# A change to a kernel

A Trainium2 kernel in Tile. Each change is traced through the code before it is run; then its result is given, and at the end why.

## The inputs

From the reference program:

~~~python
kernel_name = 'mk_conv_preact_d2_conv_nhwc64_970ad4'
~~~

The reference program's inputs, by name, type and shape:

~~~text
x: float32 [1, 512, 512, 64]
L0_conv_src_mask: int32 [1, 512]
L0_conv_norm_scale: float32 [64]
L0_conv_norm_bias: float32 [64]
L0_conv_Wl: float32 [64, 128]
L0_conv_bl: float32 [128]
L0_conv_Wr: float32 [64, 128]
L0_conv_br: float32 [128]
L0_conv_Wlg: float32 [64, 128]
L0_conv_blg: float32 [128]
L0_conv_Wrg: float32 [64, 128]
L0_conv_brg: float32 [128]
L0_conv_Wog: float32 [64, 128]
L0_conv_bog: float32 [128]
L0_conv_out_norm_scale: float32 [128]
L0_conv_out_norm_bias: float32 [128]
L0_conv_Wo: float32 [128, 64]
L0_conv_bo: float32 [64]
L1_conv_src_mask: int32 [1, 512]
L1_conv_norm_scale: float32 [64]
L1_conv_norm_bias: float32 [64]
L1_conv_Wl: float32 [64, 128]
L1_conv_bl: float32 [128]
L1_conv_Wr: float32 [64, 128]
L1_conv_br: float32 [128]
L1_conv_Wlg: float32 [64, 128]
L1_conv_blg: float32 [128]
L1_conv_Wrg: float32 [64, 128]
L1_conv_brg: float32 [128]
L1_conv_Wog: float32 [64, 128]
L1_conv_bog: float32 [128]
L1_conv_out_norm_scale: float32 [128]
L1_conv_out_norm_bias: float32 [128]
L1_conv_Wo: float32 [128, 64]
L1_conv_bo: float32 [64]
~~~

## The kernel

This version passes the check below.

~~~python
from contextlib import ExitStack
import concourse.bass as bass
import concourse.tile as tile
from concourse import mybir
from concourse._compat import with_exitstack
from concourse.masks import make_identity
F32 = mybir.dt.float32
I32 = mybir.dt.int32
AF = mybir.ActivationFunctionType
ALU = mybir.AluOpType
AX = mybir.AxisListType
PSUM = bass.MemoryType.PSUM
DRAM = bass.MemoryType.DRAM
P = 128
WIN = 4
NEAR = 2 * WIN + 1
S = 64
R4 = 4
JC = 128
JW = 24
JU = 8
NU = JC // JU
SUB = 4
LATE = 4
STEP = P - 2 * WIN
AW = S + 3 * WIN
HB = 8
HA = 8
NA = 4
NB = 32
GN_EPS = 1e-5
LN_EPS = 1e-6
_NAMES = [
    "src_mask", "norm_scale", "norm_bias", "Wl", "bl", "Wr", "br", "Wlg", "blg", "Wrg", "brg",
    "Wog", "bog", "out_norm_scale", "out_norm_bias", "Wo", "bo",
]
def col(v: bass.AP) -> bass.AP:
    return v.rearrange("(p o) -> p o", o=1)
def row(v: bass.AP) -> bass.AP:
    return v.rearrange("(o n) -> o n", o=1)
def mid(v: bass.AP, n: int) -> bass.AP:
    p, c = v.shape
    return v.unsqueeze(1).broadcast_to([p, n, c])
def last(v: bass.AP, n: int) -> bass.AP:
    p, c = v.shape
    return v.unsqueeze(2).broadcast_to([p, c, n])
class Chunk:
    def __init__(self, c: int, n: int):
        per = n // JC
        whole = (n // STEP) * per
        self.c, self.odd = c, c % 2
        self.b, cc = divmod(c, per) if c < whole else (n // STEP, 0)
        self.row = STEP * self.b
        self.tail = c == whole
        rows = n - self.row
        self.place = (JC - JW) * self.odd
        if self.tail:
            self.groups = [(self.row, JC * q) for q in range(P // rows)]
            spans = [(q * rows // R4, WIN // R4, rows // R4) for q in range(P // rows)]
        else:
            self.groups = [(self.row + 32 * r, JC * cc) for r in range(4)]
            spans = [(0, WIN // R4 if self.b else 0, (P - WIN) // R4)]
        self.rows = rows if self.tail else P
        self.wide = R4 * sum(hi - lo for _, lo, hi in spans)
        self.at = self.place + (JC - self.wide) * self.odd
        subs = [(k + self.odd) % SUB for k in range(SUB)]
        self.subs = subs
        self.steps = [(s, g) for s in subs for g in range(4)]
        if self.odd:
            self.steps[-4:] = [(0, g) for g in (3, 2, 0, 1)]
        self.units, col = [], self.at
        for q, (base, lo, hi) in enumerate(spans):
            i = lo
            while i < hi:
                ni = 1 if col % JU or i + 1 == hi else 2
                self.units.append((col, ni, base + i, R4 * i, q if self.tail else cc))
                col += ni * R4
                i += ni
        first = self.place + (JC - JW if not self.odd else 0)
        def turn(u):
            if self.tail:
                return 0
            if not self.odd:
                return 0 if u[1] == 1 else 1 if u[0] >= first else 2
            return 3 if JC <= u[0] < JC + JU else 0
        self.units.sort(key=lambda u: (turn(u), u[0]))
@with_exitstack
def tile_two_banded_layers(
    ctx: ExitStack,
    tc: tile.TileContext,
    x: bass.AP,
    layers: list,
    out: bass.AP,
):
    nc = tc.nc
    _, L, _, D = x.shape
    H = layers[0]["Wl"].shape[1]
    x, out = x[0], out[0]
    G = D // 2
    chunks = [Chunk(c, L) for c in range(L // STEP * (L // JC) + 1)]
    n_blocks = chunks[-1].b + 1
    const = ctx.enter_context(tc.tile_pool(name="const", bufs=1))
    sm = ctx.enter_context(tc.tile_pool(name="sm", bufs=2))
    dram = ctx.enter_context(tc.tile_pool(name="dram", bufs=1, space=DRAM))
    ps2 = ctx.enter_context(tc.tile_pool(name="ps2", bufs=2, space=PSUM))
    first = ctx.enter_context(ExitStack())
    ps = first.enter_context(tc.tile_pool(name="ps", bufs=3, space=PSUM))
    psa = first.enter_context(tc.tile_pool(name="psa", bufs=1, space=PSUM))
    mid_x = dram.tile([L, L, D], F32, name="mid_x")
    left_of = dram.tile([n_blocks, P, H * AW], F32, name="left_of")
    ident = const.tile([P, P], F32, name="ident")
    make_identity(nc, ident)
    same = const.tile([P, D], F32, name="same")
    nc.vector.tensor_tensor(same, ident[:, :D], ident[:, D:], ALU.add)
    pair = const.tile([P, G], F32, name="pair")
    nc.vector.tensor_reduce(pair, same.rearrange("p (g t) -> p g t", t=2), AX.X, ALU.add)
    nc.vector.tensor_scalar(
        same.rearrange("p (g t) -> p g t", t=2), last(pair, 2), 1.0 / (2.0 * L * L), None, ALU.mult
    )
    def one_bank():
        return ps.tile([P, 512], F32, tag="ps", name="bank")
    def two_banks():
        return ps2.tile([P, 1024], F32, tag="ps2", name="banks")
    def rsqrt(o: bass.AP, v: bass.AP, vec=nc.vector, e=nc.vector):
        p, n = v.shape
        t, u = (
            sm.tile([P, 3 * NB], F32, tag=f"rsqrt{i}", name="rsqrt", bufs=1)[:p, :n]
            for i in range(2)
        )
        vec.tensor_scalar(
            o.bitcast(I32), v.bitcast(I32), -0.5, float(0x5F3759DF), ALU.mult, ALU.add
        )
        e.tensor_tensor(t, o, o, ALU.mult)
        e.tensor_tensor(t, t, v, ALU.mult)
        e.tensor_scalar(u, t, -10.0 / 3.0, None, ALU.add)
        e.tensor_tensor(t, t, u, ALU.mult)
        e.tensor_scalar(t, t, 5.0, None, ALU.add)
        e.tensor_tensor(o, o, t, ALU.mult)
        e.tensor_tensor(t, o, o, ALU.mult)
        e.tensor_tensor(t, t, v, ALU.mult)
        e.tensor_scalar(t, t, -27.0 / 1024.0, 0.5625, ALU.mult, ALU.add)
        e.tensor_tensor(o, o, t, ALU.mult)
    PARTS = (
        ("right", 2 * H), ("left", 2 * H), ("gate", H), ("Wo", D), ("ob", 1), ("add", 2 * D),
        ("m", L // JC), ("m2", L // JC), ("near", NEAR * R4),
    )
    n_pack = sum(n for _, n in PARTS)
    def views(pack: bass.AP) -> dict:
        r, at = {}, 0
        for nm, n in PARTS:
            r[nm] = pack[:, at : at + n]
            at += n
        return r
    def runs(n0: int, n1: int):
        n = n0
        while n < n1:
            r, k = divmod(n, NEAR)
            m = min(NEAR - k, n1 - n)
            yield n - n0, r, k, m
            n += m
    def strided(v: bass.AP, at: int, *dims) -> bass.AP:
        return bass.AP(tensor=v.tensor, offset=v.offset + at, ap=[list(d) for d in dims])
    def fetch_layer(i: int, w: dict, tmp) -> dict:
        def new(nm: str, shape: list, dt=F32):
            f[nm] = tmp.tile(shape, dt, name=f"{nm}_{i}")
            return f[nm]
        f = {}
        load = nc.scalar.dma_start
        new("raw", [P, 5 * H])
        new("ns", [P, 1])
        new("nb", [P, 1])
        for e in range(2):
            part = slice(e * D, (e + 1) * D)
            for n, nm in enumerate(("r", "rg", "l", "lg", "og")):
                load(f["raw"][part, n * H : (n + 1) * H], w[f"W{nm}"])
            load(f["ns"][part], col(w["norm_scale"]))
            load(f["nb"][part], col(w["norm_bias"]))
        new("brow", [1, 5 * H])
        for n, nm in enumerate(("r", "rg", "l", "lg", "og")):
            load(f["brow"][:, n * H : (n + 1) * H], row(w[f"b{nm}"]))
        load(new("osc", [H, 1]), col(w["out_norm_scale"]))
        load(new("obr", [H, 1]), col(w["out_norm_bias"]))
        load(new("wo", [H, D]), w["Wo"])
        load(new("bo", [1, D]), row(w["bo"]))
        load(new("mi", [1, L], I32), w["src_mask"])
        load(new("mq", [P, R4], I32), w["src_mask"][0].rearrange("(q r) -> q r", r=R4))
        nc.gpsimd.memset(new("ci", [P, R4, NEAR], I32), 0)
        load(f["ci"][1 : P - 1], strided(w["src_mask"], R4 - WIN, (R4, P - 2), (1, R4), (1, NEAR)))
        m = w["src_mask"]
        for r in range(R4):
            load(f["ci"][:1, r, WIN - r :], m[:, : NEAR - WIN + r])
            load(f["ci"][P - 1 :, r, : NEAR - 1 - r], m[:, L - NEAR + 1 + r :])
        return f
    def solve_layer(i: int, f: dict, r: dict, tmp, half: bass.AP):
        raw, brow = f["raw"], f["brow"]
        nc.vector.tensor_scalar(brow, brow, 1.0 / D, None, ALU.mult)
        hb = tmp.tile([P, P], F32, tag="hb", name=f"hb{i}")
        nc.vector.tensor_scalar(hb, half, f["nb"], None, ALU.mult)
        aug = tmp.tile([P, 5 * H], F32, tag="aug", name=f"aug{i}")
        nc.vector.tensor_scalar(aug, raw, f["ns"], None, ALU.mult)
        for nm, lo, hi in (("right", 0, 2), ("left", 2, 4), ("gate", 4, 5)):
            lo, hi = lo * H, hi * H
            pm = one_bank()[:, : hi - lo]
            nc.tensor.matmul(pm, lhsT=half, rhs=aug[:, lo:hi], start=True, stop=True)
            pb = one_bank()[:, : hi - lo]
            nc.tensor.matmul(pb, lhsT=hb, rhs=raw[:, lo:hi], start=True, stop=False)
            nc.tensor.matmul(pb, lhsT=ones_row, rhs=brow[:, lo:hi], start=False, stop=True)
            nc.vector.tensor_tensor(r[nm], aug[:, lo:hi], pm, ALU.subtract)
            nc.vector.tensor_tensor(r[nm], r[nm], pb, ALU.add)
        osc = f["osc"]
        tiny = tmp.tile([H, 1], F32, tag="tiny", name=f"tiny{i}")
        nc.vector.tensor_tensor(tiny, osc, osc, ALU.mult)
        nc.vector.tensor_scalar(tiny, tiny, 1e-37, None, ALU.is_lt)
        keep_os = tmp.tile([H, 1], F32, tag="keep_os", name=f"keep_os{i}")
        nc.vector.tensor_scalar(keep_os, tiny, -1.0, 1.0, ALU.mult, ALU.add)
        nc.vector.tensor_tensor(osc, osc, keep_os, ALU.mult)
        nc.vector.tensor_scalar(tiny, tiny, 1e-18, None, ALU.mult)
        nc.vector.tensor_tensor(osc, osc, tiny, ALU.add)
        inv = tmp.tile([H, 1], F32, tag="inv", name=f"inv{i}")
        nc.vector.reciprocal(inv, osc)
        nc.vector.tensor_tensor(r["ob"], f["obr"], inv, ALU.mult)
        nc.vector.tensor_scalar(r["Wo"], f["wo"], osc, None, ALU.mult)
        pb = one_bank()
        nc.tensor.matmul(pb[:, :D], lhsT=ones_row, rhs=f["bo"], start=True, stop=True)
        add = r["add"].rearrange("p (t c) -> p t c", c=D)
        nc.vector.tensor_copy(add[:, 0, :], pb[:, :D])
        mf = tmp.tile([1, L], F32, tag="mf", name=f"mf{i}")
        nc.vector.tensor_copy(mf, f["mi"])
        pm = one_bank()
        mt = tmp.tile([1, L], F32, tag="mt", name=f"mt{i}")
        nc.vector.tensor_copy(
            mt.rearrange("o (n t k) -> o n t k", t=2, k=2),
            mf.rearrange("o (n k t) -> o n t k", t=2, k=2),
        )
        for q in range(L // JC):
            nc.tensor.matmul(
                pm[:, q : q + 1], lhsT=mt[:, q * JC : (q + 1) * JC], rhs=ones_row[:, :1],
                start=True, stop=True,
            )
        nc.vector.tensor_copy(r["m"], pm[:, : L // JC])
        nc.vector.tensor_tensor(r["m2"], r["m"], r["m"], ALU.mult)
        nc.vector.tensor_scalar(r["m2"], r["m2"], 1.0 / H, None, ALU.mult)
        nc.vector.tensor_copy(r["near"].rearrange("p (r k) -> p r k", k=NEAR), f["ci"])
        mq = tmp.tile([P, R4], F32, tag="mqf", name=f"mqf{i}")
        nc.vector.tensor_copy(mq, f["mq"])
        nc.vector.tensor_tensor(mq, mq, mq, ALU.mult)
        near = r["near"].rearrange("p (r k) -> p r k", k=NEAR)
        nc.vector.tensor_tensor(near, near, last(mq, NEAR), ALU.mult)
    def shifted(i: int, r: dict, tmp):
        add = r["add"].rearrange("p (t c) -> p t c", c=D)
        if i == 0:
            bias = tmp.tile([P, G], F32, name="bias")
            nc.vector.tensor_reduce(
                bias, add[:, 0, :].rearrange("p (g t) -> p g t", t=2), AX.X, ALU.add
            )
            nc.vector.scalar_tensor_tensor(bias, bias, 0.5, total, ALU.mult, ALU.add)
            spread(shift, bias)
        op = ALU.add if i else ALU.subtract
        nc.vector.tensor_tensor(add[:, 0, :], add[:, 0, :], shift, op)
        nc.vector.tensor_copy(add[:, 1, :], add[:, 0, :])
    def spread(o: bass.AP, v: bass.AP):
        nc.vector.tensor_copy(o.rearrange("p (g t) -> p g t", t=2), last(v, 2))
    ga = const.tile([P, D], F32, name="ga")
    gb = const.tile([P, D], F32, name="gb")
    def group_affine(mean: bass.AP, var: bass.AP, pool):
        ve = pool.tile([P, D], F32, name="g_ve")
        nc.vector.tensor_scalar(ve, var, GN_EPS, None, ALU.add)
        rsqrt(ga, ve)
        nc.vector.scalar_tensor_tensor(gb, mean, -1.0, ga, ALU.mult, ALU.mult)
    def input_stats(meanwhile):
        flat = x.rearrange("h w c -> (h w) c").rearrange("(p n) c -> p n c", p=P)
        per = L * L // P
        nt = min(128, per)
        n_t = per // nt
        with tc.tile_pool(name="gnx", bufs=3) as gx, tc.tile_pool(name="gns", bufs=1) as gs:
            st = gs.tile([P, G, n_t, 6], F32, name="gn_st")
            for t in range(n_t):
                xt = gx.tile([P, nt, D], F32, name="gn_x")
                en.sync.dma_start(xt, flat[:, t * nt : (t + 1) * nt, :])
                for g in range(G):
                    en.vector.bn_stats(st[:, g, t, :], xt[:, :, 2 * g : 2 * g + 2])
                meanwhile(t)
            parts = st.rearrange("p g t (s k) -> p g (t s) k", k=3)
            nm = 2 * n_t
            mean = gs.tile([P, G], F32, name="gn_mean")
            own = gs.tile([P, G], F32, name="gn_own")
            between = gs.tile([P, G], F32, name="gn_between")
            off = gs.tile([P, G, nm], F32, name="gn_off")
            nc.vector.tensor_reduce(mean, parts[:, :, :, 1], AX.X, ALU.add)
            nc.vector.tensor_scalar(mean, mean, 1.0 / nm, None, ALU.mult)
            nc.vector.tensor_tensor(off, parts[:, :, :, 1], last(mean, nm), ALU.subtract)
            nc.vector.tensor_reduce(own, parts[:, :, :, 2], AX.X, ALU.add)
            nc.vector.tensor_tensor(off, off, off, ALU.mult)
            nc.vector.tensor_reduce(between, off, AX.X, ALU.add)
            nc.vector.scalar_tensor_tensor(own, own, 1.0 / nt, between, ALU.mult, ALU.add)
            pm = one_bank()
            nc.tensor.matmul(pm[:, :G], lhsT=all_ones, rhs=mean, start=True, stop=True)
            tot = total
            nc.vector.tensor_scalar(tot, pm[:, :G], 1.0 / P, None, ALU.mult)
            dev = gs.tile([P, G], F32, name="gn_dev")
            nc.vector.tensor_tensor(dev, mean, tot, ALU.subtract)
            nc.vector.tensor_tensor(dev, dev, dev, ALU.mult)
            nc.vector.scalar_tensor_tensor(dev, own, 1.0 / nm, dev, ALU.mult, ALU.add)
            pv = one_bank()
            nc.tensor.matmul(pv[:, :G], lhsT=all_ones, rhs=dev, start=True, stop=True)
            var = gs.tile([P, G], F32, name="gn_var")
            nc.vector.tensor_scalar(var, pv[:, :G], 1.0 / P, None, ALU.mult)
            mc = gs.tile([P, D], F32, name="gn_mc")
            vc = gs.tile([P, D], F32, name="gn_vc")
            spread(mc, tot)
            spread(vc, var)
            group_affine(mc, vc, gs)
    pack = const.tile([P, n_pack], F32, name="pack")
    spare = dram.tile([P, n_pack], F32, name="spare")
    w = views(pack)
    class InOrder:
        def __init__(self, engine):
            self.engine = engine
        def __getattr__(self, name: str):
            f = getattr(self.engine, name)
            return lambda *a, **k: tc.keep_in_program_order(f(*a, **k))
    class en:
        tensor, vector, scalar, gpsimd, sync = map(
            InOrder, (nc.tensor, nc.vector, nc.scalar, nc.gpsimd, nc.sync)
        )
    zp = ctx.enter_context(tc.tile_pool(name="zp", bufs=12))
    class Unit:
        def __init__(self, at: int, group: tuple = None, s: int = 0, r: int = 0, near=None):
            self.at, self.group, self.s, self.r, self.near = at, group, s, r, near
    def load(src: bass.AP, u: Unit):
        u.z = zp.tile([P, JU, D], F32, tag="z", name="z")
        if u.near is None:
            i, j = u.group
            en.sync.dma_start(
                u.z.rearrange("p j c -> p (j c)"),
                strided(
                    src, (i * L + j + 32 * u.s) * D, (L * D, 32), (JU * D, 4), (1, JU * D)
                ),
            )
            return
        spans = [(0, u.near, u.near + JU)]
        if u.near + JU > NEAR * R4:
            spans = [(o, u.near, u.near + R4) for o in range(0, JU, R4)]
        for o0, n0, n1 in spans:
            for o, r, k, m in runs(n0, n1):
                z = u.z[:, o0 + o : o0 + o + m, :].rearrange("q m c -> q (m c)")
                at, q0, q1 = r * (L + 1) + k - WIN, 0, P
                pieces = []
                if r == 0 and k < WIN:
                    q0, g = 1, min(m, WIN - k)
                    pieces = [(0, 0, g, 0), (0, g, m, at + g)]
                if r == R4 - 1 and k + m > WIN + 1:
                    q1, g = P - 1, max(0, WIN + 1 - k)
                    end = (P - 1) * R4 * (L + 1) + at
                    pieces = [(P - 1, 0, g, end), (P - 1, g, m, L * L - m)]
                en.sync.dma_start(
                    z[q0:q1],
                    strided(
                        src, (q0 * R4 * (L + 1) + at) * D, (R4 * (L + 1) * D, q1 - q0), (1, m * D)
                    ),
                )
                for q, g0, g1, a in pieces:
                    if g0 < g1:
                        en.sync.dma_start(
                            z[q : q + 1, g0 * D : g1 * D],
                            strided(src, a * D, (D, 1), (1, (g1 - g0) * D)),
                        )
    def affine(u: Unit, engine):
        engine.tensor_tensor(u.z, u.z, mid(ga, JU), ALU.mult)
        engine.tensor_tensor(u.z, u.z, mid(gb, JU), ALU.add)
    def inner_stats(u: Unit, st: bass.AP, k: int):
        en.vector.bn_stats(st[:, k, :], u.z[:, 2 * k : 2 * k + 2, :].rearrange("p t c -> p c t"))
    def inner_norm(u: Unit):
        z = u.z.rearrange("p (k t) c -> p k t c", t=2)
        m = u.mean.unsqueeze(3).broadcast_to([P, JU // 2, 2, D])
        en.gpsimd.tensor_tensor(z, z, m, ALU.subtract)
        en.gpsimd.tensor_tensor(u.z, u.z, last(u.rs, D), ALU.mult)
    def transposed(u: Unit):
        if u.near is None and u.at > NU:
            u.pt = [two_banks().rearrange("c (n x) -> c n x", n=2)[:, :, : JU // 2 * S]]
            halves = [u.pt[0][:, n] for n in range(2)]
        else:
            halves = [one_bank()[:, : JU // 2 * S] for n in range(2)]
            u.pt = [h.unsqueeze(1) for h in halves]
        for k in range(JU // 2):
            for n in range(2):
                part = slice(n * S, (n + 1) * S)
                o = halves[n][:, k * S : (k + 1) * S]
                if u.near is None:
                    o = halves[n].rearrange("c (i k g) -> c k i g", i=16, k=4)[:, k]
                en.tensor.transpose(
                    o, u.z[part, 2 * k : 2 * k + 2, :].rearrange("p j c -> p (j c)"),
                    ident[part, part],
                )
    def kept(u: Unit):
        if u.near is None:
            if u.r == 0:
                zT[u.at // 4] = ztp.tile([P, 4, 512], F32, tag="zT", name="zT")
            u.t = zT[u.at // 4][:, u.r]
            to = u.t.rearrange("c (n x) -> c n x", n=2)
        else:
            u.t = ztg.tile([P, 512], F32, tag="zg", name="zn")
            to = u.t.rearrange("c (k n p) -> c n k p", n=2, p=S)
        for n, pt in enumerate(u.pt):
            v = pt if u.near is None else pt.rearrange("c n (k p) -> c n k p", p=S)
            en.scalar.activation(to[:, n : n + pt.shape[1]], v, AF.Identity, bias=1.0)
        if u.near is None:
            en.sync.dma_start(later[u.at // NU][:, u.s, u.r * 512 : (u.r + 1) * 512], u.t)
    def projected(of, q: int, w: bass.AP):
        pr = two_banks().rearrange("p (e k h) -> p e k h", e=2, k=2)
        for k in range(2):
            for e in range(2):
                part = slice(e * D, (e + 1) * D)
                en.tensor.matmul(
                    pr[:, e, k, :], lhsT=of(part, 2 * q + k), rhs=w[part], start=True, stop=True
                )
        return pr
    class Right:
        def __init__(self, n: int, g: int, at: int):
            self.n, self.g, self.at = n, g, at
    def right(u: Right, q: int, w: dict):
        t = zT[u.n].rearrange("c r (i k g) -> c k g (r i)", k=4, g=4)
        pr = projected(lambda part, k: t[part, k, u.g], q, w["right"])
        pr = pr.rearrange("p e k h -> p (e k) h")
        sg = wk.tile([P, 4, H], F32, tag="sg", name="sg", bufs=2)
        en.scalar.activation(sg, pr[:, :, H:], AF.Sigmoid)
        en.vector.tensor_tensor(
            RO[:, :, u.at + 4 * q : u.at + 4 * q + 4, :],
            pr[:, :, :H].rearrange("p j (h t) -> p h j t", t=2),
            sg.rearrange("p j (h t) -> p h j t", t=2), ALU.mult,
        )
    def left(u: Unit, q: int, w: dict):
        n0 = u.near + 4 * q
        pr = projected(
            lambda part, k: u.t[part].rearrange("c (k p) -> c k p", p=P)[:, k], q, w["left"]
        )
        sg = wk.tile([P, 4, H], F32, tag="sg", name="sg", bufs=2)
        en.scalar.activation(sg, pr.rearrange("p e k h -> p (e k) h")[:, :, H:], AF.Sigmoid)
        sg = sg.rearrange("p (e k) h -> p e k h", e=2)
        near = w["near"][:, n0 : n0 + 4].rearrange("p (k e) -> p e k", e=2).unsqueeze(3)
        en.gpsimd.tensor_tensor(sg, sg, near.broadcast_to([P, 2, 2, H]), ALU.mult)
        side = RO[:, :, JC + 32 : JC + 32 + NEAR * R4 // 2 * 2, :].rearrange("p h j t -> p h (j t)")
        side = side.rearrange("p h (t n) -> p h t n", t=2)
        for e in range(2):
            en.vector.tensor_tensor(
                side[:, :, :, n0 + e : n0 + 4 : 2].rearrange("p h t k -> p k h t"),
                pr[:, e, :, :H].rearrange("p k (h t) -> p k h t", t=2),
                sg[:, e].rearrange("p k (h t) -> p k h t", t=2), ALU.mult,
            )
        for r in range(R4):
            if not n0 < NEAR * (r + 1) <= n0 + 4:
                continue
            for q0, nq, row, a in spots:
                for t in range(2):
                    en.sync.dma_start(
                        strided(
                            left_of, ((row + r) * H + t) * AW + a + r,
                            (R4 * H * AW + R4, nq), (2 * AW, H // 2), (1, NEAR),
                        ),
                        side[q0 : q0 + nq, :, t, NEAR * r : NEAR * (r + 1)],
                    )
    spots = []
    for b in range(n_blocks - 1):
        for e in range(2):
            spots.append(((STEP * b + e * S) // R4, S // R4, b * P + e * S, WIN * e))
    tail = chunks[-1]
    for q in range(len(tail.groups)):
        spots.append((
            tail.row // R4, tail.rows // R4, tail.b * P + q * tail.rows,
            q * tail.rows % S // tail.rows * (tail.rows + WIN),
        ))
    def take_left(c: int, h: int) -> bass.AP:
        A = lp.tile([P, HA, AW], F32, tag="A", name="A")
        en.sync.dma_start(
            A.rearrange("p h a -> p (h a)"),
            left_of[chunks[c].b][:, h * HA * AW : (h + 1) * HA * AW],
        )
        return A
    def mix(c: Chunk, A: bass.AP, h0: int):
        W = c.wide
        m1 = W // 2 if c.tail else S
        m0 = W // 2 if c.tail else W - S + 2 * WIN
        v = m0 + m1 - W
        n = HB if HB * m0 <= 512 else HB // 2
        todo = []
        for h1 in range(h0, h0 + HB, n):
            pb = two_banks()
            ph = [
                pb[:, e * 512 : e * 512 + n * m].rearrange("j (h w) -> j h w", w=m)
                for e, m in enumerate((m0, m1))
            ]
            for h in range(n):
                for e in range(2):
                    part, o = slice(e * S, (e + 1) * S), ph[e][:, h]
                    a = A[part, h1 % HA + h]
                    if c.tail:
                        rhs = a[:, : 2 * (c.rows + WIN)].rearrange("p (q x) -> p q x", q=2)
                        rhs = rhs[:, :, 2 * WIN : c.rows + WIN]
                        o = o.rearrange("j (q x) -> j q x", q=2)
                    else:
                        rhs = a[:, WIN : WIN + m1] if e else a[:, S + 2 * WIN - m0 : S + 2 * WIN]
                    en.tensor.matmul(
                        o, lhsT=RO[part, (h1 + h) // 2, c.place : c.place + JC, h % 2], rhs=rhs,
                        start=True, stop=True,
                    )
            o = RO[:, h1 // 2 : (h1 + n) // 2, c.at : c.at + W, :]
            x, y = (p.rearrange("j (h t) w -> j h w t", t=2) for p in ph)
            en.scalar.copy(o[:, :, :m0], x)
            en.vector.tensor_copy(o[:, :, m0:], y[:, :, v:])
            if v:
                o = o[:, :, m0 - v : m0]
                todo.append((o, o, y[:, :, :v], ALU.add))
        for args in todo:
            en.vector.tensor_tensor(*args)
    class Out:
        def __init__(self, c: Chunk, unit: tuple):
            self.chunk = c
            self.c, self.ni, self.i4, i, self.m = unit
            row, self.j = c.groups[self.m] if c.tail else c.groups[0]
            self.row, self.n_looks = row + i, 2 * self.ni
            self.k = c.units.index(unit)
            self.last = self.k == len(c.units) - 1
    def out_stats(o: Out, st: bass.AP, k: int):
        en.vector.bn_stats(
            st[:, k, :],
            RO[:, :, o.c + 2 * k : o.c + 2 * k + 2, :].rearrange("p h j t -> p h t j"),
        )
    def solve(w: dict, ins: list, outs: list, sti, sto):
        ni, no = len(ins) * JU, R4 * sum(o.ni for o in outs)
        spans = []
        for o in outs:
            n = R4 * o.ni
            if spans and spans[-1][0] == o.m:
                n += spans.pop()[1]
            spans.append((o.m, n))
        v = sm.tile([P, 3 * NB], F32, tag="var", name="var", bufs=1)[:, : ni + no]
        r = sm.tile([P, 3 * NB], F32, tag="rs", name="rs", bufs=3)[:, : ni + no]
        if ni:
            en.vector.tensor_scalar(
                v[:, :ni].rearrange("p (k t) -> p k t", t=2), sti[:, : ni // 2, 2::3],
                1.0 / D, LN_EPS, ALU.mult, ALU.add,
            )
            for n, u in enumerate(ins):
                u.rs = r[:, n * JU : (n + 1) * JU]
        if no:
            at = 0
            for m, n in spans:
                en.vector.tensor_scalar(
                    v[:, ni + at : ni + at + n].rearrange("p (k t) -> p k t", t=2),
                    sto[:, at // 2 : (at + n) // 2, 2::3],
                    w["m2"][:, m : m + 1], LN_EPS, ALU.mult, ALU.add,
                )
                at += n
            nm = sm.tile([P, NB + R4], F32, tag="nm", name="nm")[:, :no]
            en.vector.tensor_scalar(
                nm.rearrange("p (k t) -> p k t", t=2), sto[:, : no // 2, 1::3], -1.0, None,
                ALU.mult,
            )
        rsqrt(r, v, en.vector, en.gpsimd)
        if no:
            ro = r[:, ni:]
            at = 0
            for m, n in spans:
                en.gpsimd.tensor_scalar(
                    ro[:, at : at + n], ro[:, at : at + n], w["m"][:, m : m + 1], None, ALU.mult
                )
                at += n
            en.gpsimd.tensor_tensor(nm, nm, ro, ALU.mult)
            at = 0
            for o in outs:
                n = R4 * o.ni
                o.rs, o.nm = ro[:, at : at + n], nm[:, at : at + n]
                at += n
    def norm(o: Out):
        o.on = onp.tile([P, JU, H], F32, tag="on", name="on")
        for j in range(R4 * o.ni):
            en.scalar.activation(
                o.on[:, j, :].rearrange("p (h t) -> p h t", t=2), RO[:, :, o.c + j, :],
                AF.Identity, bias=o.nm[:, j : j + 1], scale=o.rs[:, j : j + 1],
            )
    def recall(o: Out):
        t = ztg.tile([P, 512], F32, tag="zg", name="zg")
        o.t = t[:, : 256 * o.ni].rearrange("c (s x) -> c s x", s=SUB)
        en.sync.dma_start(o.t, later[o.chunk.c][:, :, o.i4 * S : (o.i4 + o.ni) * S])
    def gates(o: Out, w: dict):
        n = 256 * o.ni
        pgs = [one_bank()[:, :n] for e in range(2)]
        for k in range(4):
            for e, pg in enumerate(pgs):
                part = slice(e * D, (e + 1) * D)
                en.tensor.matmul(
                    pg.rearrange("h (k y s g) -> h k s y g", k=4, s=SUB, g=4)[:, k],
                    lhsT=w["gate"][part],
                    rhs=o.t[part].rearrange("c s (y k g) -> c k s y g", k=4, g=4)[:, k],
                    start=True, stop=True,
                )
        g = gp.tile([H, 1024], F32, tag="gate", name="gate")
        o.g = g[:, : 2 * n]
        to = o.g.rearrange("h (q e k x) -> h e q k x", q=2, e=2, k=2)
        for e, pg in enumerate(pgs):
            en.scalar.activation(
                to[:, e], pg.rearrange("h (q k x) -> h q k x", q=2, k=2), AF.Sigmoid
            )
    def turned(o: Out, w: dict, acc_to):
        ni = o.ni
        pts = [one_bank()[:, : 256 * ni] for n in range(2)]
        for i in range(R4 * ni):
            for n, pt in enumerate(pts):
                part = slice(n * S, (n + 1) * S)
                v = pt.rearrange("h (r y s) -> h y s r", r=JU, s=JU)
                en.tensor.transpose(v[:, i], o.on[part, i, :], ident[part, part])
        z = ZH[o.n % len(ZH)][:, : 512 * ni].rearrange("h (x n s) -> h n x s", n=2, s=JU)
        g = o.g.rearrange("h (x n s) -> h n x s", n=2, s=JU)
        for n, pt in enumerate(pts):
            more = {"accum_out": acc_to(n)} if acc_to else {}
            en.vector.scalar_tensor_tensor(
                z[:, n], pt.rearrange("h (x s) -> h x s", s=JU), w["ob"], g[:, n],
                ALU.add, ALU.mult, **more,
            )
    def rows_of(v: bass.AP, o: Out):
        return strided(
            v, (o.row * L + o.j) * D, (L * D, R4 * o.ni), (JU * D, JC // JU), (1, JU * D)
        )
    def fetch(src: bass.AP, o: Out, w: dict, n: int):
        o.n, o.xr = n, XR[n % len(XR)]
        en.sync.dma_start(o.xr[: o.ni * S], rows_of(src, o))
    def biased(o: Out, w: dict):
        f = o.xr[: o.ni * S].rearrange("p (j c) -> p j c", c=2 * D)
        en.gpsimd.tensor_tensor(f, f, mid(w["add"][: o.ni * S], JU // 2), ALU.add)
    def end(dst: bass.AP, o: Out, w: dict):
        ni = o.ni
        po = one_bank()
        z = ZH[o.n % len(ZH)][:, : 512 * ni].rearrange(
            "h (q t k i x) -> h q k t i x", q=2, t=2, k=2, i=ni
        )
        for r in range(JU):
            q, k, t = r // 4, r // 2 % 2, r % 2
            for i in range(ni):
                en.tensor.matmul(
                    po[i * S : (i + 1) * S, r * D : (r + 1) * D], lhsT=z[:, q, k, t, i],
                    rhs=w["Wo"], start=True, stop=True,
                )
        f = o.xr[: ni * S]
        en.vector.tensor_tensor(f, po[: ni * S], f, ALU.add)
        en.sync.dma_start(rows_of(dst, o), f)
    def sums(o: Out, first: bool, final: bool):
        n = o.ni * S
        for r in range(JU):
            v, t = o.xr[:n, r * D : (r + 1) * D], r % 2
            en.tensor.matmul(
                acc[t * D : (t + 1) * D], lhsT=v, rhs=v,
                start=first and r < 2, stop=final and r >= JU - 2,
            )
    def layer(src: bass.AP, dst: bass.AP, w: dict, stats: bool, then=None):
        n_chunks = len(chunks)
        units, rights, outs, lefts, mixes, looks, slabs = {}, {}, {}, {}, {}, {}, {}
        free = NA * [NU]
        slots = [(10, 6), (11, 6), (12, 6)], [(13, 3), (14, 3), (15, 3), (16, 7)]
        slots += tuple([(n + k, 4) for k in range(4)] for n in (17, 21))
        for ch in chunks:
            c = ch.c
            t0 = (c + 1) * NU + LATE
            for k in range(NU):
                r = k % 4
                units[c * NU + k] = Unit(c * NU + k, group=ch.groups[r], s=ch.subs[k // 4], r=r)
                s, g = ch.steps[k]
                rights[c * NU + LATE + k] = Right(
                    c * SUB + ch.subs.index(s), g, ch.place + s * 32 + g * JU
                )
            ahead_one = len(ch.units) == NU and not ch.tail
            k = t0 + 14 - ahead_one
            own = [Out(ch, u) for u in ch.units]
            for f, o in enumerate(own):
                outs[k + f] = o
            f = 0
            for n, spots_of in enumerate(slots):
                m = 4 + (ahead_one and n == 0)
                todo = [(o, k) for o in own[f : f + m] for k in range(o.n_looks)]
                f += m
                size = 5 if n == 0 and not ahead_one else None
                for at, cap in spots_of:
                    cap = cap if size is None or at == spots_of[-1][0] else size
                    looks.setdefault(t0 + at, []).extend(todo[:cap])
                    todo = todo[cap:]
                assert not todo
            step = [t0 + n for n, k in enumerate((2, 1, 2, 2, 1, 2, 1, 2, 2, 1)) for _ in range(k)]
            for n, t in enumerate(step):
                mixes.setdefault(t, []).append((c, n * HB))
            for h in range(H // HA):
                slabs.setdefault(free[-NA], []).append((c, h))
                free.append(step[(h + 1) * (HA // HB) - 1] + 1)
        for n in range(0, NEAR * R4, JU):
            t = 1 + n // JU * 2
            lefts[t] = Unit(t, near=n)
        first_t, last_t = min(outs), max(outs)
        def inputs(t: int) -> list:
            return [d[t] for d in (units, lefts) if t in d]
        loads, affines, inners = {}, {}, {}
        count = [1, 1, 2, 1, 2, 1, 1, 2, 1, 1, 1, 0, 1, 1, 0, 0]
        ahead = {}
        done = -4 - NU
        for t in range(-7 - NU, n_chunks * NU):
            for _ in range(1 if 0 <= t < NU else count[t % NU]):
                ahead[done + 7] = t
                done += 1
        for t in range(n_chunks * NU):
            for u in inputs(t):
                loads.setdefault(ahead[t] - 2, []).append(u)
                affines.setdefault(ahead[t], []).append(u)
                inners.setdefault(ahead[t] + 1, []).append((t, u))
        early = [u for t in sorted(loads) for u in loads[t] if u.near is None and u.at < 7]
        for u in early:
            load(src, u)
        yield
        A, sti, sto, then_affine, tot = {}, {}, None, [], None
        for t in range(min(loads), last_t + 3):
            if then and t == max(units) + 2:
                then()
            for u in loads.get(t, []):
                if u not in early:
                    load(src, u)
            if t + 1 in outs:
                fetch(src, outs[t + 1], w, t + 1)
            for c, h in slabs.get(t, []):
                A[c, h] = take_left(c, h)
            if t + 2 in outs:
                recall(outs[t + 2])
            looking = []
            for o, k in looks.get(t, []):
                if sto is None:
                    sto = sm.tile([P, NB // 2 + 2, 6], F32, tag="sto", name="sto"), []
                st, os = sto
                if k == 0:
                    os.append(o)
                n = sum(p.n_looks for p in os[:-1])
                looking.append((o, st[:, n : n + o.n_looks, :], k))
            for v in looking[:3]:
                out_stats(*v)
            for u in affines.pop(t, []):
                affine(u, en.vector if u.at < NU + 4 else en.gpsimd)
            if t % 4 == 0 and t > NU:
                then_affine = affines.pop(t + 1, [])
            todo = []
            for at, u in inners.get(t, []):
                key = (at + 1) // 4
                if key not in sti:
                    sti[key] = sm.tile([P, 3 * NB // 4, 6], F32, tag="sti", name="sti", bufs=3), []
                st, us = sti[key]
                n = len(us) * (JU // 2)
                u.mean = st[:, n : n + JU // 2, 1::3]
                todo += [(u, st[:, n : n + JU // 2, :], k) for k in range(JU // 2)]
                us.append(u)
            if t in rights:
                right(rights[t], 0, w)
            for v in looking[3:5]:
                out_stats(*v)
            if t in outs:
                gates(outs[t], w)
            if t in rights:
                right(rights[t], 1, w)
            if t in lefts:
                for q in range(min(JU, NEAR * R4 - lefts[t].near) // 4):
                    left(lefts[t], q, w)
            for u in inputs(t + 2):
                inner_norm(u)
            if t in outs:
                o = outs[t]
                if stats and (tot is None or o.chunk is not tot[0]):
                    tot = o.chunk, sm.tile([H, 2 * NU], F32, tag="tot", name="tot")
                    en.vector.memset(tot[1], 0.0)
                i = 2 * o.k
                turned(o, w, (lambda n: tot[1][:, i + n : i + n + 1]) if stats else None)
                if stats and o.last:
                    en.vector.tensor_reduce(
                        whole[:, o.chunk.c : o.chunk.c + 1], tot[1], AX.X, ALU.add
                    )
            for u in inputs(t + 1):
                transposed(u)
                kept(u)
            if t in outs:
                biased(outs[t], w)
            for v in looking[5:]:
                out_stats(*v)
            for v in todo:
                inner_stats(*v)
            if t - 1 in outs:
                end(dst, outs[t - 1], w)
            if stats and t - 2 in outs:
                sums(outs[t - 2], t - 2 == first_t, t - 2 == last_t)
            if t % 4 == 0:
                st, us = sti.pop((t + 4) // 4, (None, []))
                so, os = sto or (None, [])
                sto = None
                for u in then_affine:
                    affine(u, en.gpsimd)
                then_affine = []
                if us or os:
                    solve(w, us, os, st, so)
            if t + 1 in outs:
                norm(outs[t + 1])
            for n, (c, h0) in enumerate(mixes.get(t, [])):
                mix(chunks[c], A[c, h0 // HA], h0)
    class Slices:
        def __init__(self, t: bass.AP):
            self.t, self.at = t.rearrange("p j h -> p (j h)"), 0
        def tile(self, shape: list, dtype, name: str, tag: str = None) -> bass.AP:
            n = shape[1] * (shape[2] if len(shape) > 2 else 1)
            v = self.t[:, self.at : self.at + n]
            self.at += n
            return v.rearrange("p (i c) -> p i c", i=shape[1]) if len(shape) > 2 else v
    def mid_stats(sm):
        sums = sm.tile([P, 2], F32, tag="t_sums", name="t_sums")
        sq = sm.tile([P, D], F32, tag="t_sq", name="t_sq")
        every = sm.tile([H, 1], F32, tag="t_all", name="t_all")
        nc.vector.tensor_reduce(every, whole, AX.X, ALU.add)
        ps_sum = one_bank()
        nc.tensor.matmul(ps_sum[:D, :1], lhsT=w["Wo"], rhs=every, start=True, stop=True)
        nc.vector.memset(sums, 0.0)
        nc.vector.tensor_copy(sums[:D, 0:1], ps_sum[:D, :1])
        for t in range(2):
            part = slice(t * D, (t + 1) * D)
            nc.vector.tensor_tensor(sq[part], acc[part], ident[part, part], ALU.mult)
        nc.vector.tensor_reduce(sums[:, 1:2], sq, AX.X, ALU.add)
        rhs = sm.tile([P, 2, D], F32, tag="t_rhs", name="t_rhs")
        for i in range(2):
            nc.vector.tensor_scalar(rhs[:, i, :], same, sums[:, i : i + 1], None, ALU.mult)
        ones = sm.tile([P, P], F32, tag="t_ones", name="t_ones")
        nc.vector.memset(ones, 1.0)
        pm = one_bank()[:, : 2 * D]
        nc.tensor.matmul(
            pm, lhsT=ones, rhs=rhs.rearrange("p i c -> p (i c)"), start=True, stop=True
        )
        ev = sm.tile([P, 2 * D], F32, tag="t_ev", name="t_ev")
        nc.vector.tensor_copy(ev, pm)
        var = sm.tile([P, D], F32, tag="t_var", name="t_var")
        nc.vector.tensor_tensor(var, ev[:, :D], ev[:, :D], ALU.mult)
        nc.vector.tensor_tensor(var, ev[:, D:], var, ALU.subtract)
        nc.vector.tensor_scalar(var, var, 0.0, None, ALU.max)
        group_affine(ev[:, :D], var, sm)
    two = layer(mid_x, out, w, False)
    one = layer(x, mid_x, w, True, lambda: next(two))
    with tc.tile_pool(name="setup", bufs=1) as tmp:
        all_ones = tmp.tile([P, P], F32, name="all_ones")
        nc.vector.memset(all_ones, 1.0)
        ones_row = tmp.tile([1, P], F32, name="ones_row")
        nc.vector.memset(ones_row, 1.0)
        shift = tmp.tile([P, D], F32, name="shift")
        total = tmp.tile([P, G], F32, name="total")
        half = tmp.tile([P, P], F32, name="half")
        nc.vector.memset(half, 0.0)
        for e in range(2):
            nc.vector.memset(half[e * D : (e + 1) * D, e * D : (e + 1) * D], 1.0 / D)
        nothing = tmp.tile([P, H * AW // 2], F32, name="nothing")
        nc.gpsimd.memset(nothing, 0.0)
        got = [fetch_layer(i, v, tmp) for i, v in enumerate(layers)]
        later_pack = tmp.tile([P, n_pack], F32, name="later_pack")
        def meanwhile(t: int):
            if t in (7, 11):
                i = int(t == 11)
                solve_layer(i, got[i], (w, views(later_pack))[i], tmp, half)
        input_stats(meanwhile)
        next(one)
        for b in range(n_blocks):
            for i in range(2):
                en.sync.dma_start(
                    left_of[b][:, i * H * AW // 2 : (i + 1) * H * AW // 2], nothing
                )
        for i, r in enumerate((w, views(later_pack))):
            shifted(i, r, tmp)
        nc.scalar.dma_start(spare, later_pack)
    keep = ctx.enter_context(tc.tile_pool(name="keep", bufs=1))
    RO = keep.tile([P, H // 2, 2 * JC - JW, 2], F32, name="RO")
    XR = [keep.tile([P, JU * D], F32, name=f"XR{i}") for i in range(4)]
    ZH = [keep.tile([H, 1024], F32, name=f"ZH{i}") for i in range(2)]
    whole = keep.tile([H, len(chunks)], F32, name="whole")
    acc = psa.tile([P, 512], F32, name="acc")[:, :D]
    zT = {}
    later = dram.tile([len(chunks), P, SUB, 2048], F32, name="later")
    ztp = ctx.enter_context(tc.tile_pool(name="ztp", bufs=2))
    ztg = ctx.enter_context(tc.tile_pool(name="ztg", bufs=2))
    lp = ctx.enter_context(tc.tile_pool(name="lp", bufs=NA))
    wk = ctx.enter_context(tc.tile_pool(name="wk", bufs=3))
    onp = ctx.enter_context(tc.tile_pool(name="onp", bufs=1))
    gp = ctx.enter_context(tc.tile_pool(name="gp", bufs=1))
    next(one, None)
    nc.sync.dma_start(pack, spare)
    mid_stats(Slices(onp.tile([P, JU, H], F32, tag="on", name="on")))
    first.close()
    ps = ctx.enter_context(tc.tile_pool(name="ps_all", bufs=4, space=PSUM))
    next(two, None)
_INS = ["x"] + [f"L{i}_conv_{n}" for i in range(2) for n in _NAMES]
def build(arrays):
    import concourse.bacc as _bacc
    nc = _bacc.Bacc("TRN2", target_bir_lowering=False, num_devices=1)
    aps = {}
    for name in _INS:
        a = arrays[f"in_{name}_dram"]
        aps[name] = nc.dram_tensor(
            f"in_{name}_dram", a.shape, mybir.dt.from_np(a.dtype), kind="ExternalInput"
        ).ap()
    out = nc.dram_tensor("out_0_dram", aps["x"].shape, F32, kind="ExternalOutput").ap()
    layers = [{n: aps[f"L{i}_conv_{n}"] for n in _NAMES} for i in range(2)]
    with tile.TileContext(nc) as tc:
        tile_two_banded_layers(tc, aps["x"], layers, out)
    return nc
def kernel(**inputs):
    import numpy as _np
    from concourse.bass_utils import run_bass_kernel_spmd as _run
    arrays = {f"in_{n}_dram": _np.ascontiguousarray(inputs[n]) for n in _INS}
    nc = build(arrays)
    r = _run(nc, [arrays], core_ids=[0])
    return r.results[0]["out_0_dram"]
~~~

## The check

Each version is built for the chip and then run in the instruction-level simulator with its race detector on. The run must end, and the outputs must be finite and agree with the reference within bounds. A version can fail by a data race, a semaphore race, a deadlock, NaN or inf, wrong values, a read of memory that it has not written, or a refusal by the build. The simulator fills memory that was never written with NaN and refuses most reads of bytes that still belong to an earlier tile. Tile gives a tile its slot at its first write; tiles of one tag take their slots in the order in which the code first writes them, while other ready work may be reordered; a deadlock over slots is found when the kernel is built. The race detector takes semaphore waits and drains, with what follows from them, as order. Queue order serves between TensorE's matmuls and transposes, except in the row-tile case below; on another engine it does not order a compute instruction's write after an earlier compute instruction's read, whatever the distance. It also counts as data races, when nothing orders them, two engines on one PSUM bank and 32-partition quadrant, reads included; two matmuls from different row tiles of one tiling mode into one bank and quadrant; and two Pool instructions in which different Q7 cores both read or both write the same 16 partitions, the cores being counted from each operand's start partition. A wait on an engine's compute instruction covers its earlier compute instructions. Most reads of SBUF or PSUM bytes last written under another tensor's name are refused, padding included.

## Change 1, to the kernel above

~~~diff
--- before.py
+++ after.py
@@ -510,8 +510,7 @@
             if v:
                 o = o[:, :, m0 - v : m0]
                 todo.append((o, o, y[:, :, :v], ALU.add))
-        for args in todo:
-            en.vector.tensor_tensor(*args)
+        return todo
     class Out:
         def __init__(self, c: Chunk, unit: tuple):
             self.chunk = c
@@ -798,8 +797,11 @@
                     solve(w, us, os, st, so)
             if t + 1 in outs:
                 norm(outs[t + 1])
-            for n, (c, h0) in enumerate(mixes.get(t, [])):
-                mix(chunks[c], A[c, h0 // HA], h0)
+            both = []
+            for c, h0 in mixes.get(t, []):
+                both += mix(chunks[c], A[c, h0 // HA], h0)
+            for args in both:
+                en.vector.tensor_tensor(*args)
     class Slices:
         def __init__(self, t: bass.AP):
             self.t, self.at = t.rearrange("p j h -> p (j h)"), 0
~~~

### Trace

1. Hunks in order.
 - `mix`: the closing loop `for args in todo: en.vector.tensor_tensor(*args)` becomes `return todo`. The entries are `(o, o, y[:, :, :v], ALU.add)`, where `o` is a slice of `RO` in SBUF and `y` is a view of a PSUM tile of tag `ps2`.
 - `layer`: each step collects the lists of all its mixes in `both` and issues the adds after the last mix. The tiles touched are those of `two_banks()`, from pool `ps2` with `bufs=2`, `[P, 1024]` F32, which is 4 KiB or two banks each.

2. Sizes. `mi` is `[1, L]` and `mq` is `[P, R4]` over the same mask, so L = 128·4 = 512. `projected` views 1024 columns as `e=2, k=2` with 2H left over, so H = 128. Hence `per` = 4, `whole` = (512 // 120)·4 = 16, and there are 17 chunks. Chunks 0 to 3 have b = 0, chunks 4 to 15 have b = 1 to 3, and chunk 16 is the tail.

3. How many tiles does one `mix` take?
 - b = 0: the span is `(0, 0, 31)`, so W = 124, m1 = 64, m0 = 124 − 64 + 8 = 68 and v = 8. `HB * m0` = 544 exceeds 512, so n = 4. The `h1` loop runs twice: two PSUM tiles, two entries in `todo`.
 - b > 0: the span is `(0, 1, 31)`, so W = 120, m0 = 64 and v = 8. 8·64 = 512, so n = 8: one tile, one entry.
 - Tail: m0 = m1 = W/2, v = 0, no entries.

4. How many mixes share a step? `step` uses the counts (2, 1, 2, 2, 1, 2, 1, 2, 2, 1), which add to 16 = H / HB. So the first mix step of every chunk, t0 + 2, carries two mixes. For chunk 0, t0 = 16 + 4 = 20, so t = 22 holds `(0, 0)` and `(0, 8)`.

5. Middle trip, chunk 4 onwards: two mixes take two tiles, and the adds follow. Both tiles hold the two slots until the adds run, and no third `two_banks()` is requested before them within the step. The next request, in `right` or `transposed` of a later step, is written after the adds. These chunks close.

6. First trip, chunk 0 at t = 22. Name the four tiles T1 to T4 in code order: T1 and T2 in the first `mix`, T3 and T4 in the second. T1 and T2 occupy both slots of `ps2`. T3 gets its slot at its first write, `en.tensor.matmul(o, lhsT=RO[...]...)`, so that matmul needs T1 released. A release depends on all accessors of the tile, and T1's accessors are the matmuls, `en.scalar.copy(o[:, :, :m0], x)`, `en.vector.tensor_copy(o[:, :, m0:], y[:, :, v:])` and now the deferred add on `y[:, :, :v]`.

7. Could the scheduler hoist T1's add ahead of T3's work? The add goes through `en.vector`, and `InOrder.__getattr__` wraps every call in `tc.keep_in_program_order`. On VectorE the code order is copy T1, copy T2, copy T3, copy T4, add T1, add T2, add T3, add T4. Add T1 therefore stands behind copy T3. Copy T3 reads what T3's matmuls write, those matmuls need T3's slot, and that slot needs add T1. The cycle is closed: matmul T3 → copy T3 → add T1 → release T1 → matmul T3.

8. Did the earlier code avoid this? There each `mix` issued its adds before returning, so adds T1 and T2 preceded copy T3 in VectorE order, and at most two tiles were alive. The removed loop carried exactly that release point.

9. Remaining places. The operands are unchanged: one PSUM input and one SBUF input per add, which VectorE may take, as the Trainium skill's PSUM page limits it to one PSUM tensor input. The `RO` overlap columns `m0 - v : m0` are per head range, and the two mixes of a step write different heads, so moving the add mixes no values. For a `(c, h0)` pair, `o[:, :, :m0]` is written by ScalarE before the add in code. `mix` on the tail returns an empty list, so `both +=` is valid. Step space does not grow.

10. Weighing. The only fault found is the slot cycle for b = 0 chunks. It rests on pool depth and program order, not on timing, so it is met on every schedule, and a slot deadlock is reported while the kernel is built, before any value or race could be seen. The forecast is a deadlock at t = 22 of the first layer, on the third `ps2` tile.

Verdict before the run: it deadlocks (chance of passing: 3 in 100).

### Result

The version deadlocked.

~~~text
DeadlockException: Deadlock detected!
Tile banks_2258 (needed by I-2259, InstMatmult from kernel.py::321) is waiting for a slot of tag 'ps2' of pool 'ps2' (bufs=2); all of that tag's slots are held by banks_2236, banks_2247.
Tile A_2290 (needed by I-2291, InstDMACopy from kernel.py::321) is waiting for a slot of tag 'A' (without tag= or offset=, a tile's tag is its name) of pool 'lp' (bufs=4); all of that tag's slots are held by A_2000, A_2002, A_2004, A_2288.
If the tiles on a line above must be live at the same time, raise bufs= for their tag or give some of them another tag.
  line 912, in kernel: nc = build(arrays)
  line 905, in build: with tile.TileContext(nc) as tc:
~~~

## Trying a fix

Step 7 holds: banks_2236 and banks_2247 are T1 and T2, banks_2258 is T3 behind the deferred adds. The first pair is at t = 20. A_2290 follows: A_2000 awaits the second mix. Pending adds must be issued before that mix when two tiles are held.

~~~diff
--- before.py
+++ after.py
@@ -800,4 +800,8 @@
             both = []
             for c, h0 in mixes.get(t, []):
+                if len(both) > 1:
+                    for args in both:
+                        en.vector.tensor_tensor(*args)
+                    both = []
                 both += mix(chunks[c], A[c, h0 // HA], h0)
             for args in both:
~~~

For b = 0 the first mix returns two entries, so both adds precede the second mix and release T1 and T2 in time. For b > 0 one entry is pending, and two mixes fill exactly two slots before the deferred adds. The tail returns none. No tile is added, and A slabs are freed once the second mix runs. A further slot cycle in the deferred b > 0 order is the remaining, small risk. Chance of passing: 95 in 100.

The patched version passed the check.

The run confirms that issuing two pending adds before the next `mix` removes the cycle, and that no second fault was behind it; the patched version was not run on a chip. The patch cures the fault for the check. It gives up the deferral across mixes for chunks 0 to 3, where the order is the passing kernel's again, and keeps it where b > 0. The add could also be issued inside `mix` when `n` is below `HB`.

## Why change 1 failed

The deciding rule is that a tile of a tag takes a slot at its first write and waits until one is free. It is stated with the check, and the deadlock report names the tag and its holders. Before the change, the loop `for args in todo:` at the end of each `mix` prevented this: the adds of both its tiles stood in VectorE's order ahead of the next `mix`'s copies.

On a chip. The build stops while the instructions are being ordered, so no program exists and nothing reaches a chip.

The trace in hindsight. The forecast was right, by the right cause. Step 7 decided it, on the arithmetic of steps 3 and 6.

Step 4 is false in "the first mix step of every chunk, t0 + 2" and "t = 22 holds `(0, 0)` and `(0, 8)`": `enumerate` starts at 0, so the pair falls in step t0, which is 20 for chunk 0. Steps 6 ("at t = 22") and 10 ("a deadlock at t = 22") carry the same error; the value is 20. The two mixes, four tiles and the cycle are unaffected.

Step 7 takes the effect of `tc.keep_in_program_order` from its name, since its body is not printed; the message agrees, and so does the pass of the patched version, which moves only adds in that order.

To carry over. When a change defers the last read of pool tiles past a loop, count the tiles of that tag first written before that read, in the case that takes the most tiles (here the one with the smallest `n`), and compare with `bufs`. If the deferred reads are kept in program order behind work on later tiles, one tile too many closes a cycle.
